# A change to a kernel

A Trainium2 kernel in Tile for eight cores. Each change is traced through the code before it is run; then its result is given, and at the end why.

## The inputs

From the reference program:

~~~python
kernel_name = 'mk_adaln_ffn_d1_seqx_r8_42eab4'
~~~

The reference program's inputs, by name, type and shape, before any split over the cores:

~~~text
x: bfloat16 [64, 32, 512]
cond_128: bfloat16 [64, 128]
L0_cond_W0: bfloat16 [128, 128]
L0_cond_b0: bfloat16 [128]
L0_cond_W1: bfloat16 [128, 128]
L0_cond_b1: bfloat16 [128]
L0_cond_W2: bfloat16 [128, 8]
L0_cond_b2: bfloat16 [8]
L0_cond_weight: bfloat16 [8, 32, 32, 1]
L0_cond_bias_k: bfloat16 [8, 32]
L0_ffn_gate_w: bfloat16 [512, 8]
L0_ffn_up_w: bfloat16 [512, 1024]
L0_ffn_down_w: bfloat16 [1024, 512]
L0_ffn_fc1_w: bfloat16 [512, 256]
L0_ffn_fc2_w: bfloat16 [256, 512]
L0_ffn_expert_w: bfloat16 [256, 256]
L0_ffn_ln_gamma: bfloat16 [512]
L0_ffn_ln_beta: bfloat16 [512]
~~~

## The kernel

This version passes the check below.

~~~python
import concourse.bass as bass
import concourse.tile as tile
from concourse import mybir
from concourse.libnrt import (
    PhysicalAddress,
    get_dma_mask_from_physical,
    logical_to_physical_core_id,
)
BF = mybir.dt.bfloat16
F32 = mybir.dt.float32
ALU = mybir.AluOpType
ACTF = mybir.ActivationFunctionType
AX = mybir.AxisListType
EPS = 1e-5
ARMS = 256
ALL, LEFT, RIGHT = slice(0, 512), slice(0, 256), slice(256, 512)
ZCOLS = ((slice(0, 384), slice(384, 512)), (slice(0, 256),), (slice(0, 256),))
LANDINGS = (
    (((1, 3), LEFT), ((3, 6), LEFT), ((1, 3), RIGHT), ((3, 6), RIGHT), ((6, 7), ALL), ((7, 8), ALL)),
    (((1, 3), ALL), ((3, 6), ALL), ((6, 8), ALL)),
    (((1, 3), ALL), ((3, 6), ALL), ((6, 8), ALL)),
)
FIRST = [sum(len(n) for n in LANDINGS[:w]) for w in range(4)]
def input_shard_spec() -> dict[str, tuple]:
    eight = ("core_a", "core_b", "hbm")
    return {"x": (eight, None, None), "cond_128": (eight, None)}
def _root(arm):
    lg = arm.logical - arm.logical % 8
    phys = logical_to_physical_core_id(lg, arm.node_id_4, trn_type="TRN2")
    mask = get_dma_mask_from_physical(int(arm) % 128, phys)
    return PhysicalAddress.from_phys(phys), mask
def _arriving(ranks):
    p0 = logical_to_physical_core_id(0, 0, trn_type="TRN2")
    masks = [get_dma_mask_from_physical(logical_to_physical_core_id(k, 0, trn_type="TRN2"), p0) for k in ranks]
    return sum(bin(m).count("1") for m in masks)
def kernel(tc: tile.TileContext, ins: dict, outs: list) -> None:
    nc = tc.nc
    with (
        tc.tile_pool(name="w", bufs=1) as wp,
        tc.tile_pool(name="s", bufs=1) as sp,
        tc.tile_pool(name="ps_a", bufs=1, space=bass.MemoryType.PSUM) as ps_a,
        tc.tile_pool(name="ps_1", bufs=1, space=bass.MemoryType.PSUM) as ps_1,
        tc.tile_pool(name="ps_u", bufs=4, space=bass.MemoryType.PSUM) as ps_u,
        tc.tile_pool(name="ps_z", bufs=2, space=bass.MemoryType.PSUM) as ps_z,
        nc.allow_non_contiguous_dma(reason="small transposed loads"),
        nc.allow_low_precision("bf16 operands of matmuls"),
        tc.manual_schedule(),
    ):
        _body(tc, nc, ins, outs[0], wp, sp, ps_a, ps_1, ps_u, ps_z)
def _body(tc, nc, ins, out, wp, sp, ps_a, ps_1, ps_u, ps_z):
    x, cond = ins["x"], ins["cond_128"]
    POOL, SP = mybir.EngineType.Pool, mybir.EngineType.SP
    pe, act, dve, pool, sync = nc.tensor, nc.scalar, nc.vector, nc.gpsimd, nc.sync
    recv = [wp.tile([128, 8, 512], BF, name=f"recv{t}") for t in range(2)]
    outsb = [wp.tile([128, n], BF, name=f"outsb{n}_{w}") for w, n in enumerate((512, 256, 256))]
    condT = sp.tile([128, 8], BF, name="condT")
    w0 = sp.tile([128, 128], BF, name="w0")
    w1 = sp.tile([128, 128], BF, name="w1")
    w2 = sp.tile([128, 8], BF, name="w2")
    b0 = sp.tile([128, 1], BF, name="b0")
    b1 = sp.tile([128, 1], BF, name="b1")
    b2 = sp.tile([1, 8], BF, name="b2")
    wk = sp.tile([128, 2, 32], BF, name="wk")
    bk = sp.tile([8, 32], BF, name="bk")
    gw = sp.tile([128, 4, 8], BF, name="gw")
    x_sb = wp.tile([128, 2, 512], BF, name="x_sb")
    fc1 = wp.tile([128, 4, 256], BF, name="fc1")
    ew = wp.tile([128, 2, 256], BF, name="ew")
    fc2 = wp.tile([128, 2, 512], BF, name="fc2")
    up = [wp.tile([128, 4, 256], BF, name=f"up{i}") for i in range(4)]
    dn = [wp.tile([128, 4, 512], BF, name=f"dn{i}") for i in range(2)]
    gam = wp.tile([128, 512], BF, name="gam")
    bet = wp.tile([128, 512], BF, name="bet")
    gam2 = wp.tile([128, 256], BF, name="gam2")
    bet2 = wp.tile([128, 256], BF, name="bet2")
    xs = wp.tile([128, 2, 256], BF, name="xs")
    ident = sp.tile([128, 128], BF, name="ident")
    warm = sp.tile([128, 256], BF, name="warm")
    ones = sp.tile([128, 128], BF, name="ones")
    epst = sp.tile([128, 1], F32, name="epst")
    act.preload_act_table_set("gelu_and_others")
    dve.memset(warm[:], 0.0)
    dve.memset(ident[:], 1.0)
    dve.memset(ones[:], 1.0)
    dve.memset(epst[:], EPS)
    upv = ins["L0_ffn_up_w"][:, :].rearrange("(j p) m -> p j m", p=128)
    dnv = ins["L0_ffn_down_w"][:, :].rearrange("(i j p) m -> i p j m", p=128, i=2)
    for dst, src in (
        (condT[:], cond[:, :].rearrange("b d -> d b")),
        (w0[:], ins["L0_cond_W0"][:, :]),
        (w1[:], ins["L0_cond_W1"][:, :]),
        (wk[:], ins["L0_cond_weight"][:, :, :, :].rearrange("(c k) o i u -> (k o) c (i u)", c=2)),
        (w2[:], ins["L0_cond_W2"][:, :]),
        (ew[:], ins["L0_ffn_expert_w"][:, :].rearrange("(j p) m -> p j m", p=128)),
        (x_sb[:], x[:, :, :].rearrange("(g b) i h -> (b i) g h", g=2)),
        (fc2[:], ins["L0_ffn_fc2_w"][:, :].rearrange("(j p) m -> p j m", p=128)),
        (up[0][:], upv[:, :, 0:256]),
        (up[1][:], upv[:, :, 256:512]),
        (up[2][:], upv[:, :, 512:768]),
        (up[3][:], upv[:, :, 768:1024]),
        (fc1[:], ins["L0_ffn_fc1_w"][:, :].rearrange("(j p) m -> p j m", p=128)),
        (dn[0][:], dnv[0]),
        (dn[1][:], dnv[1]),
        (bet[:], ins["L0_ffn_ln_beta"][:].partition_broadcast(128)),
        (gam[:], ins["L0_ffn_ln_gamma"][:].partition_broadcast(128)),
        (bet2[:], ins["L0_ffn_ln_beta"][:].rearrange("(s h) -> s h", s=2).unsqueeze(1).to_broadcast([2, 64, 256])),
        (gam2[:], ins["L0_ffn_ln_gamma"][:].rearrange("(s h) -> s h", s=2).unsqueeze(1).to_broadcast([2, 64, 256])),
    ):
        sync.dma_start(out=dst, in_=src)
    pool.dma_start(out=b0[:], in_=ins["L0_cond_b0"][:].rearrange("(p o) -> p o", o=1))
    pool.dma_start(out=b1[:], in_=ins["L0_cond_b1"][:].rearrange("(p o) -> p o", o=1))
    pool.dma_start(out=b2[:], in_=ins["L0_cond_b2"][:].rearrange("(o k) -> o k", o=1))
    pool.dma_start(out=bk[:], in_=ins["L0_cond_bias_k"][:, :])
    pool.affine_select(out=ident[:], in_=ident[:], pattern=[[-1, 128]], compare_op=ALU.is_equal,
                       fill=0.0, base=0, channel_multiplier=1)
    pool.dma_start(out=gw[:], in_=ins["L0_ffn_gate_w"][:, :].rearrange("(j p) e -> p j e", p=128))
    for v in range(2):
        for s in range(2):
            pool.tensor_copy(out=xs[64 * s:64 * s + 64, v, :],
                             in_=x_sb[64 * v:64 * v + 64, 1, 256 * s:256 * s + 256])
    wz = ps_z.tile([128, 512], F32, name="z")
    def dummy(n, count=1):
        for _ in range(count):
            pe.matmul(wz[:, :n], lhsT=warm[:, :128], rhs=warm[:, :n], start=True, stop=True)
    dummy(256, 10)
    h1p = ps_a.tile([128, 8], F32, name="a")
    pe.matmul(h1p[:], lhsT=w0[:], rhs=condT[:], start=True, stop=True)
    h1 = sp.tile([128, 8], BF, name="h1")
    act.activation(out=h1[:], in_=h1p[:], func=ACTF.Gelu, bias=b0[:, 0:1])
    dummy(256, 2)
    h2p = ps_a.tile([128, 8], F32, name="a")
    pe.matmul(h2p[:], lhsT=w1[:], rhs=h1[:], start=True, stop=True)
    h2s = sp.tile([128, 8], BF, name="h2s")
    act.activation(out=h2s[:], in_=h2p[:], func=ACTF.Gelu, bias=b1[:, 0:1])
    act.preload_act_table_set("natural_log_exp_and_others")
    h2 = sp.tile([128, 8, 32], BF, name="h2")
    wkr = sp.tile([128, 2, 4, 32], BF, name="wkr")
    dve.tensor_copy(out=wkr[:], in_=wk[:].unsqueeze(2).to_broadcast([128, 2, 4, 32]))
    dve.tensor_copy(out=h2[:], in_=h2s[:].unsqueeze(2).to_broadcast([128, 8, 32]))
    dummy(256, 2)
    lg = ps_a.tile([128, 2, 8], F32, name="a")
    for g in range(2):
        pe.matmul(lg[:, g, :], lhsT=ones[0:1, :], rhs=b2[:], start=g == 0, stop=False, skip_group_check=True)
    wtp = ps_u.tile([128, 8, 32], F32, name="u")
    for c in range(2):
        pe.matmul(wtp[:, 4 * c:4 * c + 4, :].rearrange("p k o -> p (k o)"),
                  lhsT=wkr[:, c].rearrange("p b i -> p (b i)"), rhs=ident[:],
                  start=True, stop=True, skip_group_check=True)
    for g in range(2):
        pe.matmul(lg[:, g, :], lhsT=h2[:, 4 * g:4 * g + 4, :].rearrange("p b i -> p (b i)"), rhs=w2[:],
                  start=False, stop=True, skip_group_check=True)
    etp = ps_z.tile([128, 2, 256], F32, name="z")
    for mj in range(2):
        for lj in range(2):
            pe.matmul(etp[:, mj, lj * 128:(lj + 1) * 128], lhsT=ew[:, lj, mj * 128:(mj + 1) * 128],
                      rhs=ident[:], start=True, stop=True, skip_group_check=True)
    dummy(256, 3)
    mx = sp.tile([128, 2], F32, name="mx")
    dve.tensor_reduce(out=mx[:], in_=lg[:], axis=AX.X, op=ALU.max)
    ls = sp.tile([128, 2, 8], F32, name="ls")
    dve.tensor_tensor(out=ls[:], in0=lg[:], in1=mx[:].unsqueeze(2).to_broadcast([128, 2, 8]), op=ALU.subtract)
    wt = sp.tile([128, 32, 8], BF, name="wt")
    dve.tensor_copy(out=wt[:].rearrange("p o k -> p k o"), in_=wtp[:])
    es = sp.tile([128, 2, 8], BF, name="es")
    act.activation(out=es[:], in_=ls[:], func=ACTF.Exp)
    et = sp.tile([128, 2, 256], BF, name="et")
    act.copy(out=et[:, 0, :], in_=etp[:, 0, :])
    pr = sp.tile([128, 2, 32, 8], BF, name="pr")
    sm = sp.tile([128, 2], F32, name="smx")
    rs = sp.tile([128, 2], F32, name="rs")
    red = sp.tile([128, 2, 32], F32, name="red")
    ag = sp.tile([128, 2, 32], BF, name="ag")
    def mix(g):
        dve.tensor_tensor(out=pr[:, g], in0=wt[:], in1=es[:, g, :].unsqueeze(1).to_broadcast([128, 32, 8]), op=ALU.mult)
    def reduce(g):
        dve.tensor_reduce(out=red[:, g], in_=pr[:, g], axis=AX.X, op=ALU.add)
    def scale(g):
        dve.tensor_scalar(out=ag[:, g], in0=red[:, g], scalar1=rs[:, g:g + 1], scalar2=None, op0=ALU.mult)
    mix(0)
    dve.tensor_reduce(out=sm[:], in_=es[:], axis=AX.X, op=ALU.add)
    reduce(0)
    dve.reciprocal(out=rs[:], in_=sm[:])
    scale(0)
    mix(1)
    esp = ps_a.tile([8, 256], F32, name="a")
    for g in range(2):
        pe.matmul(esp[:, g * 128:(g + 1) * 128], lhsT=es[:, g, :], rhs=ident[:], start=True, stop=True,
                  skip_group_check=True)
    esT = [sp.tile([8, 128], BF, name=f"esT{g}") for g in range(2)]
    for g in range(2):
        act.copy(out=esT[g][:], in_=esp[:, g * 128:(g + 1) * 128])
    abp = [ps.tile([128, 32], F32, name=n) for ps, n in ((ps_1, "u"), (ps_a, "a"))]
    agb = [sp.tile([128, 32], BF, name=f"agb{g}") for g in range(2)]
    def bias(g):
        pe.matmul(abp[g][:], lhsT=esT[g][:], rhs=bk[:], start=True, stop=True)
        act.activation(out=agb[g][:], in_=abp[g][:], func=ACTF.Copy, scale=rs[:, g:g + 1])
    bias(0)
    act.copy(out=et[:, 1, :], in_=etp[:, 1, :])
    xcT = wp.tile([128, 4, 2, 4, 32], BF, name="xcT")
    xps = [ps_u.tile([128, 2, 4, 32], F32, name="u") for _ in range(4)]
    def conv(g):
        for j in range(4):
            for b in range(4):
                pe.matmul(xps[b][:, g, j, :], lhsT=x_sb[32 * b:32 * b + 32, g, j * 128:(j + 1) * 128],
                          rhs=ag[32 * b:32 * b + 32, g, :], start=g == 0 and j == 0, stop=False, skip_group_check=True)
        for j in range(4):
            for b in range(4):
                pe.matmul(xps[b][:, g, j, :], lhsT=ones[32 * b:32 * b + 1, :], rhs=agb[g][32 * b:32 * b + 1, :],
                          start=False, stop=True, skip_group_check=True)
        for b in range(4):
            if b < 2:
                act.copy(out=xcT[:, :, g, b, :], in_=xps[b][:, g])
            else:
                dve.tensor_copy(out=xcT[:, :, g, b, :], in_=xps[b][:, g])
    mps = [ps_z.tile([128, 512], F32, name="z") for _ in range(2)]
    mm = wp.tile([128, 2, 512], BF, name="mm")
    def fold(lj, mj):
        pe.matmul(mps[lj][:], lhsT=et[:, mj, lj * 128:(lj + 1) * 128], rhs=fc2[:, mj, :], start=mj == 0, stop=mj == 1)
    fold(0, 0)
    bias(1)
    conv(0)
    reduce(1)
    scale(1)
    fold(1, 0)
    fold(0, 1)
    fold(1, 1)
    for lj in range(2):
        act.copy(out=mm[:, lj, :], in_=mps[lj][:])
    xc2 = xcT[:].rearrange("p j g b o -> p j (g b o)")
    def xc(j, t):
        return xc2[:, j, t * 128:(t + 1) * 128]
    r2 = wp.tile([128, 2, 8, 128], BF, name="r2")
    def up_matmul(u, t, h, cs):
        for c in cs:
            for j in range(4):
                pe.matmul(u[:, c, :], lhsT=up[2 * h + c // 2][:, j, (c % 2) * 128:(c % 2 + 1) * 128], rhs=xc(j, t),
                          start=j == 0, stop=j == 3, skip_group_check=True)
    def up_half(t, h, ps=ps_u, middle=None):
        u = ps.tile([128, 4, 128], F32, name="z" if ps is ps_z else "u")
        up_matmul(u, t, h, (0, 1, 2))
        if middle:
            middle()
        up_matmul(u, t, h, (3,))
        r1 = up_relu(u, t, h)
        dve.tensor_tensor(out=r2[:, t, 4 * h:4 * h + 4, :], in0=r1[:], in1=r1[:], op=ALU.mult)
    def up_relu(u, t, h):
        r1 = sp.tile([128, 4, 128], BF, name=f"r1_{t}{h}")
        act.activation(out=r1[:], in_=u[:], func=ACTF.Relu)
        return r1
    up_half(0, 0, ps_1, lambda: conv(1))
    up_half(0, 1, ps_z)
    gp = ps_a.tile([128, 2, 8], F32, name="a")
    for t in range(2):
        for j in range(4):
            pe.matmul(gp[:, t, :], lhsT=xc(j, t), rhs=gw[:, j, :], start=j == 0, stop=j == 3, skip_group_check=True)
    gs = sp.tile([128, 2, 8], F32, name="gs")
    act.copy(out=gs[:], in_=gp[:])
    top = sp.tile([128, 2, 8], F32, name="top")
    rw = sp.tile([128, 2], F32, name="rw")
    rwr = sp.tile([128, 2, 128], BF, name="rwr")
    for t in range(2):
        dve.max(out=top[:, t, :], in_=gs[:, t, :])
    dve.tensor_tensor(out=rw[:], in0=top[:, :, 0], in1=top[:, :, 1], op=ALU.add)
    dve.tensor_copy(out=rwr[:], in_=rw[:].unsqueeze(2).to_broadcast([128, 2, 128]))
    up_half(1, 0)
    xl = wp.tile([128, 2, 256], BF, name="xl")
    xlp = ps_u.tile([128, 2, 256], F32, name="u")
    for l in range(2):
        for j in range(4):
            pe.matmul(xlp[:, l, :], lhsT=fc1[:, j, l * 128:(l + 1) * 128], rhs=xc2[:, j, :],
                      start=j == 0, stop=j == 3, skip_group_check=True)
    xb = [wp.tile([128, n], F32, name=f"xb{w}") for w, n in enumerate((512, 256, 256))]
    pool.tensor_tensor(out=xb[0][:], in0=x_sb[:, 0, :], in1=bet[:], op=ALU.add)
    for v in range(2):
        pool.tensor_tensor(out=xb[1 + v][:], in0=xs[:, v, :], in1=bet2[:], op=ALU.add)
    ov = out[:, :, :].rearrange("b i h -> (b i) h").rearrange("(r t p) h -> t p r h", t=2, p=128)
    gm = (gam, gam2, gam2)
    halves = [1, 2, 2]
    st = [sp.tile([128, halves[w], len(ZCOLS[w]), 6], F32, name=f"st{w}") for w in range(3)]
    mv = [sp.tile([128, 2], F32, name=f"mv{w}") for w in range(3)]
    lv = [sp.tile([128, 1], F32, name=f"lv{w}") for w in range(3)]
    rstd = [sp.tile([128, 1], F32, name=f"rstd{w}") for w in range(3)]
    tt = [wp.tile([128, n], F32, name=f"tt{w}") for w, n in enumerate((512, 256, 256))]
    zs = [[ps.tile([128, c.stop - c.start], F32, name=n) for c in cols]
          for cols, ps, n in zip(ZCOLS[:1], (ps_z,), "z")]
    def parts(toks):
        return ([(xl[:, l, toks], mm[:, l, :]) for l in range(2)],
                [(r2[:, toks.start // 128, c, toks.start % 128:(toks.stop - 1) % 128 + 1], dn[c // 4][:, c % 4, :])
                 for c in range(8)])
    def down(w, i, ab, first, last):
        c = ZCOLS[w][i]
        n = 128 // halves[w]
        for k, (a, b) in enumerate(ab):
            for s in range(halves[w]):
                pe.matmul(zs[w][i][n * s:n * s + n, :], lhsT=a, rhs=b[:, 256 * s + c.start:256 * s + c.stop],
                          start=first and k == 0, stop=last and k == len(ab) - 1, skip_group_check=True)
    def stats(w, i):
        dve.bn_stats(out=st[w][:, 0, i], in_=zs[w][i][:])
    def spread(w):
        act.copy(out=st[w][0:64, 1], in_=st[w][64:128, 0])
        (dve.tensor_copy if w == 2 else act.copy)(out=st[w][64:128, 1], in_=st[w][0:64, 0])
    def moments(w):
        dve.bn_aggr(out=mv[w][:], in_=st[w][:].rearrange("p a b s -> p (a b) s"))
        act.activation(out=lv[w][:], in_=mv[w][:, 1:2], func=ACTF.Ln, bias=epst[:])
    def inverse(w):
        act.activation(out=rstd[w][:], in_=lv[w][:], func=ACTF.Exp, scale=-0.5)
    def centre(w):
        for z, c in zip(zs[w], ZCOLS[w]):
            dve.scalar_tensor_tensor(out=tt[w][:, c], in0=z[:], scalar=mv[w][:, 0:1], in1=gm[w][:, c],
                                     op0=ALU.subtract, op1=ALU.mult)
    def finish(w, c):
        dve.scalar_tensor_tensor(out=outsb[w][:, c], in0=tt[w][:, c], scalar=rstd[w][:], in1=xb[w][:, c],
                                 op0=ALU.mult, op1=ALU.add)
    with tc.collective(replica_groups=[list(range(8))], shared_outs=[recv[0][:], recv[1][:]], sems=FIRST[3]) as cc_:
        def exchange(*waves):
            for arm in tc.SwitchCoreId([POOL, SP], n=ARMS):
                r = arm.logical % 8
                if r == 0 and 0 in waves:
                    cc_.wait_entry_barrier(synchronizes=[recv[0][:], recv[1][:]])
                for w in waves:
                    sems = cc_.sems[FIRST[w]:]
                    rows = slice(64 * (w - 1), 64 * w) if w else slice(0, 128)
                    into = recv[w > 0]
                    if r == 0:
                        if w == 0:
                            sync.dma_start(out=ov[0, :, 0, :], in_=outsb[0][:])
                        else:
                            pool.dma_start(out=ov[1, rows, 0, :].rearrange("q (s h) -> s q h", s=2), in_=outsb[w][:])
                        for sem, ((lo, hi), c) in zip(sems, LANDINGS[w]):
                            cc_.wait_inc(sem, halves[w] * _arriving(range(lo, hi)),
                                         acquire=[into[rows, k, c] for k in range(lo, hi)])
                            queue = pool if w and lo == 3 else sync
                            queue.dma_start(out=ov[w > 0, rows, lo:hi, c], in_=into[rows, lo:hi, c])
                        continue
                    pa, m = _root(arm)
                    for sem, ((lo, hi), c) in zip(sems, LANDINGS[w]):
                        if lo <= r < hi:
                            for s in range(halves[w]):
                                to, of = (into[rows, r, c], outsb[w][:, c]) if w == 0 else (
                                    into[rows, r, 256 * s:256 * s + 256], outsb[w][64 * s:64 * s + 64, :])
                                cc_.remote_dma(to, of, remote_sem=sem, pid=pa.pnc, routing_id=pa.rid,
                                               dma_engine_mask=m)
        rbp = ps_a.tile([128, 256], F32, name="a")
        for k in range(2):
            pe.matmul(rbp[:, k * 128:(k + 1) * 128], lhsT=rwr[:, k, :], rhs=ident[:], start=True, stop=True,
                      skip_group_check=True)
        rb = sp.tile([128, 256], F32, name="rb")
        act.copy(out=rb[:], in_=rbp[:])
        dve.tensor_tensor(out=xl[:], in0=xlp[:], in1=rb[:].unsqueeze(1).to_broadcast([128, 2, 256]), op=ALU.mult)
        lin, ffn = parts(slice(0, 128))
        down(0, 0, ffn[:4], True, False)
        down(0, 1, ffn[:4], True, False)
        down(0, 0, ffn[4:] + lin, False, True)
        stats(0, 0)
        down(0, 1, ffn[4:] + lin, False, True)
        stats(0, 1)
        u11 = [ps_u.tile([128, 4, 64], F32, name="u") for _ in range(2)]
        r11 = [sp.tile([128, 4, 64], BF, name=f"r1_11{v}") for v in range(2)]
        def up_last(v):
            n = (128, 64)[v]
            for c in range(4):
                for j in range(4):
                    for k in range(0, 128, n):
                        pe.matmul(u11[v][k:k + n, c, :],
                                  lhsT=up[2 + c // 2][:, j, c % 2 * 128 + k:c % 2 * 128 + k + n],
                                  rhs=xc(j, 1)[:, 64 * v:64 * v + 64], start=j == 0, stop=j == 3, skip_group_check=True)
        def relu(v):
            act.activation(out=r11[v][:], in_=u11[v][:], func=ACTF.Relu)
        def square(v):
            o = r2[:, 1, 4:8, 64 * v:64 * v + 64]
            if v == 0:
                act.activation(out=o, in_=r11[v][:], func=ACTF.Square)
            else:
                dve.tensor_tensor(out=o, in0=r11[v][:], in1=r11[v][:], op=ALU.mult)
        def project(w):
            zs.append([ps_u.tile([128, 256], F32, name="u")])
            lin, ffn = parts(slice(64 + 64 * w, 128 + 64 * w))
            down(w, 0, lin + ffn, True, True)
        up_last(0)
        relu(0)
        moments(0)
        square(0)
        inverse(0)
        centre(0)
        finish(0, LEFT)
        project(1)
        up_last(1)
        stats(1, 0)
        finish(0, RIGHT)
        exchange(0)
        spread(1)
        relu(1)
        moments(1)
        inverse(1)
        square(1)
        centre(1)
        finish(1, slice(0, 256))
        project(2)
        stats(2, 0)
        spread(2)
        moments(2)
        inverse(2)
        centre(2)
        finish(2, slice(0, 256))
        exchange(1, 2)
~~~

## The check

Each version is built for the chip and then run in the instruction-level simulator with its race detector on. The run must end, and the outputs must be finite and agree with the reference within bounds. A version can fail by a data race, a semaphore race, a deadlock, NaN or inf, wrong values, a read of memory that it has not written, or a refusal by the build. The simulator fills memory that was never written with NaN and refuses most reads of bytes that still belong to an earlier tile. Tile gives a tile its slot at its first write; tiles of one tag take their slots in the order in which the code first writes them, while other ready work may be reordered; a deadlock over slots is found when the kernel is built.

## Change 1, to the kernel above

~~~diff
--- before.py
+++ after.py
@@ -16,7 +16,7 @@
 ALL, LEFT, RIGHT = slice(0, 512), slice(0, 256), slice(256, 512)
 ZCOLS = ((slice(0, 384), slice(384, 512)), (slice(0, 256),), (slice(0, 256),))
 LANDINGS = (
-    (((1, 3), LEFT), ((3, 6), LEFT), ((1, 3), RIGHT), ((3, 6), RIGHT), ((6, 7), ALL), ((7, 8), ALL)),
+    (((1, 3), LEFT), ((3, 6), LEFT), ((1, 6), RIGHT), ((6, 8), ALL)),
     (((1, 3), ALL), ((3, 6), ALL), ((6, 8), ALL)),
     (((1, 3), ALL), ((3, 6), ALL), ((6, 8), ALL)),
 )
@@ -356,9 +356,9 @@
         stats(0, 1)
         u11 = [ps_u.tile([128, 4, 64], F32, name="u") for _ in range(2)]
         r11 = [sp.tile([128, 4, 64], BF, name=f"r1_11{v}") for v in range(2)]
-        def up_last(v):
+        def up_last(v, cs=range(4)):
             n = (128, 64)[v]
-            for c in range(4):
+            for c in cs:
                 for j in range(4):
                     for k in range(0, 128, n):
                         pe.matmul(u11[v][k:k + n, c, :],
@@ -372,30 +372,33 @@
                 act.activation(out=o, in_=r11[v][:], func=ACTF.Square)
             else:
                 dve.tensor_tensor(out=o, in0=r11[v][:], in1=r11[v][:], op=ALU.mult)
-        def project(w):
-            zs.append([ps_u.tile([128, 256], F32, name="u")])
-            lin, ffn = parts(slice(64 + 64 * w, 128 + 64 * w))
-            down(w, 0, lin + ffn, True, True)
+        lin1, ffn1 = parts(slice(128, 192))
+        lin2, ffn2 = parts(slice(192, 256))
+        zs += [[ps_u.tile([128, 256], F32, name="u")] for _ in range(2)]
         up_last(0)
         relu(0)
         moments(0)
         square(0)
         inverse(0)
+        down(1, 0, lin1 + ffn1[:4], True, False)
+        up_last(1, range(2))
+        down(1, 0, ffn1[4:], False, True)
+        up_last(1, range(2, 4))
+        down(2, 0, lin2 + ffn2, True, True)
         centre(0)
         finish(0, LEFT)
-        project(1)
-        up_last(1)
+        right = sp.tile([128, 256], F32, name="right")
+        act.mul(out=right[:], in_=tt[0][:, RIGHT], mul=rstd[0][:])
+        pool.tensor_tensor(out=outsb[0][:, RIGHT], in0=right[:], in1=xb[0][:, RIGHT], op=ALU.add)
+        exchange(0)
         stats(1, 0)
-        finish(0, RIGHT)
-        exchange(0)
+        relu(1)
+        square(1)
         spread(1)
-        relu(1)
         moments(1)
         inverse(1)
-        square(1)
         centre(1)
         finish(1, slice(0, 256))
-        project(2)
         stats(2, 0)
         spread(2)
         moments(2)
~~~

### Trace

1. The diff, hunk by hunk.
 - `LANDINGS[0]`: six entries become four: `(1,3) LEFT`, `(3,6) LEFT`, `(1,6) RIGHT`, `(6,8) ALL`. It touches `FIRST`, the semaphore count, and `recv[0]` landings.
 - `up_last(v, cs=range(4))`: the c loop can be split; it touches `u11[v]`.
 - `project` is removed. `lin1/ffn1`, `lin2/ffn2` and both `zs` tiles (ps_u, tag "u") are set up early. `down(1)` is split around halves of `up_last(1)`, and `down(2)` follows at once.
 - `finish(0, RIGHT)` becomes `act.mul` into new tile `right`, then a pool add into `outsb[0][:, RIGHT]`.
 - `exchange(0)` precedes `stats(1, 0)`; `relu(1)` and `square(1)` follow it; `project(2)` leaves its place after `finish(1, ...)`.

2. Semaphores. The lengths are 4, 3, 3, so `FIRST` = [0, 4, 7, 10] and `sems=FIRST[3]` asks for 10. Rank 1 meets `(1,3) LEFT` and `(1,6) RIGHT`; rank 5 meets `(3,6) LEFT` and `(1,6) RIGHT`; rank 7 meets only `(6,8) ALL`. Does the receiver expect what is sent? `wait_inc(sem, halves[0] * _arriving(range(1, 6)))` sums the masks of ranks 1 to 5, one DMA each, and the senders use the same `lo <= r < hi` test. The landings cover rows 1 to 7 and all 512 columns once: 1 to 5 by LEFT plus RIGHT, 6 and 7 by ALL. Each semaphore has its own landing, and the rank 0 copies follow the same tuples. Senders and waits agree.

3. PSUM slots of ps_u, tag "u", four slots. First writes in order are `wtp`, four `xps`, the `up_half(1, 0)` tile, `xlp`, `u11[0]`, `zs[1]`, `u11[1]`, `zs[2]`. In rotation that is 0; 1, 2, 3, 0; 1; 2; 3; 0; 1; 2. Can `zs[1]` stall for ever in slot 0? Its last tenant, `xps[3]`, is last read by the DVE copy in `conv(1)`, traced well before. `u11[1]` takes the slot of the `up_half(1, 0)` tile, whose last reader is the ACT `Relu`, also earlier. `zs[2]` takes that of `xlp`, whose reader is the DVE multiply into `xl`, earlier too. No holder depends on a later PE instruction, so no slot cycle forms.

4. Interleaved groups. `down(1)` leaves `zs[1]` open while `up_last(1, range(2))` issues `start` matmuls. Could those clear `zs[1]`'s written-bits? The Trainium skill's PSUM page limits the clear to the output's 2 KiB bank in the quadrants written. PSUM tiles are padded to a bank and both are live, so they sit in different banks. Within `zs[1]`, s = 0 writes partitions 0 to 63 and s = 1 writes 64 to 127, each with its own `start` at k = 0: separate quadrants. The second part has `first=False`, so it accumulates as intended.

5. `down(1)` operands. `lin1` is `xl[:, l, 128:192]`, written by the multiply before the first `down(0, ...)`. `ffn1` is `r2[:, 1, c, 0:64]` for c = 0..7. `up_half(1, 0)` writes c 0 to 3 through `r2[:, t, 4 * h:4 * h + 4, :]` with t = 1, h = 0. `square(0)` writes c 4 to 7, columns 0 to 64, and it is issued before `down(1, ...)`. Every byte has an earlier writer.

6. `down(2)` operands. `parts(slice(192, 256))` gives start // 128 = 1, start % 128 = 64 and end 255 % 128 + 1 = 128, so `ffn2` is `r2[:, 1, c, 64:128]`, c = 0..7. `lin2` and c = 0..3 are written as before. Who writes c = 4..7, columns 64 to 127? `up_half` is called with (0, 0), (0, 1) and (1, 0) only; (1, 1) never runs. The only writer is `square(1)`, whose output is `o = r2[:, 1, 4:8, 64 * v:64 * v + 64]` with v = 1, that is columns 64 to 128.

7. Where does `square(1)` stand now? The code order is `up_last(1, range(2, 4))`, `down(2, 0, lin2 + ffn2, True, True)`, `centre(0)`, `finish(0, LEFT)`, `act.mul`, the pool add, `exchange(0)`, `stats(1, 0)`, `relu(1)`, `square(1)`. Previously `square(1)` preceded `project(2)`. Now the read comes first in the code. Dependencies follow the order of access, so the later write becomes a write after read: `square(1)` is made to wait for `down(2)`, and nothing makes `down(2)` wait for `square(1)`.

8. Could another write fill those bytes by luck? `r2` is one `wp` tile with its own name and bufs=1, with no earlier tenant under that tag and no memset. At `down(2)`, the four matmul pairs c = 4..7 take as lhsT a [128, 64] block of `r2` that no instruction has written. The simulator holds NaN there. `zs[2]` goes into `stats(2, 0)`, `mv[2]` and `outsb[2]`. This is the same on every schedule and every core.

9. Does a deadlock pre-empt it? `down(2)` waits on nothing later, ACT's `relu(1)` waits on `up_last(1)`, and DVE's `square(1)` waits on `relu(1)` and `down(2)`, both of which can finish. No cycle.

10. The new RIGHT path. `right` is [128, 256] F32, 1 KiB per partition, in SBUF. `act.mul` reads `tt[0][:, RIGHT]`, written by `centre(0)` just before, with `rstd[0]` from `inverse(0)`; a [128, 1] pointer scale is what the ScalarE page allows. Pool then adds `xb[0][:, RIGHT]`, written by Pool long before; all its operands are in SBUF, which respects the ban on GpSimd touching PSUM. `outsb[0]` is complete before `exchange(0)` in the code, so the sends have both writers behind them.

11. Python scoping. `zs += [...]` is in `_body` itself, where `zs` is already local; `down`, `stats` and `centre` read the same list. `zs[1]` and `zs[2]` exist before use.

12. Weighing: steps 2 to 5 and 9 to 11 close. Steps 6 to 8 do not: `down(2)` reads part of `r2` before its sole writer. The forecast is a read of never-written memory at that matmul, certain on every schedule.

Verdict before the run: it reads memory that it has not written, or goes out of bounds (chance of passing: 3 in 100).

### Result

The version read memory that it had not written, or went out of bounds.

~~~text
concourse.bass_interp.WorkerFailure: Worker process crashed during simulation: 1 (exit code 1), 2 (exit code 1), 3 (exit code 1), 4 (exit code 1), 5 (exit code 1), 6 (exit code 1), 7 (exit code 1), 8 (exit code 1)
Worker 1 raised RuntimeError: Attempt to read data for sbuf tensor r2_315 (id: 60) accessed memory that's uninitialized
(The other workers' errors are in this exception's `raised`, and on stderr.)
~~~

## Trying a fix

Steps 6 to 8 found it. The message's `r2_315` is `r2`: `down(2, 0, lin2 + ffn2, True, True)` reads c = 4..7, columns 64 to 127, before `square(1)` writes them. Only `ffn2[4:]` must move behind `square(1)`; `lin2 + ffn2[:4]` may stay early.

~~~diff
--- before.py
+++ after.py
@@ -385,5 +385,5 @@
         down(1, 0, ffn1[4:], False, True)
         up_last(1, range(2, 4))
-        down(2, 0, lin2 + ffn2, True, True)
+        down(2, 0, lin2 + ffn2[:4], True, False)
         centre(0)
         finish(0, LEFT)
@@ -395,4 +395,5 @@
         relu(1)
         square(1)
+        down(2, 0, ffn2[4:], False, True)
         spread(1)
         moments(1)
~~~

The late half now follows `square(1)`, so it waits for the bytes it reads, and `stats(2, 0)` still comes after it. `zs[2]` gets six products, then four without `start`, in a bank of its own, and the first-write order over the four slots is unchanged. `relu(1)` needs only `up_last(1)`, so no cycle forms. The remaining risk is a fault in the new wave 0 landings or the `right` path that the crash hid. Chance of passing: 90 in 100.

The patched version passed the check.

The pass confirms the cause in the simulator; the patched version was not run on a chip. The patch cures the fault: `down(2, 0, ffn2[4:], False, True)` now reads what `square(1)` wrote. It gives up the early issue of those four entries only; `lin2 + ffn2[:4]` stays early. Issuing `relu(1)` and `square(1)` before the original `down(2)` call would also put the write first (not run).

## Why change 1 failed

Dependencies follow the order of the code: for SBUF bytes such as these, a read gets a wait on a write only if the write is issued before it, and a write issued later is made to wait for the read. That is how Tile derives its waits; the message itself shows only that `r2` was read where nothing had yet been written. Before the change, `project(2)` stood after `square(1)`, and that order protected these bytes.

A chip would be harmed too: the ordering leaves the matmul using whatever SBUF held, so wave 2 gets wrong values (not run).

The trace in hindsight. Steps 6 to 8 decided it. Step 12 forecast the refused read itself, and the message reports that read.

Recounted and holding: `FIRST` = [0, 4, 7, 10], the landings of ranks 1 to 7, and eleven first writes over four slots. Step 3's numbering assumes strict rotation, which is a guess about slot choice; its conclusion needs only that the earlier readers come first. The patched version passed with the same landings, the split `down(1)` and the new `right` path, which settles those doubts in the simulator only. No second fault showed.

To carry over. When any read of a tile, such as a matmul over a slice of it, is moved earlier, list the writer of every sub-block that it reads and check that each is still issued before it; here the only writer of the c = 4 to 7 half of the slice, `square(1)`, stayed behind.
